# A change to a kernel

A Trainium2 kernel in raw Bass. Each change is traced through the code before it is run; then its result is given, and at the end why.

## The inputs

From the reference program:

~~~python
kernel_name = 'mk_seq_postln_d1_jaxref_r8_8f351b'
~~~

The reference program's inputs, by name, type and shape:

~~~text
L0_attn_x: float32 [8, 512, 128]
L0_attn_Wq: float32 [128, 1024]
L0_attn_Wk: float32 [128, 1024]
L0_attn_Wv: float32 [128, 1024]
L0_attn_Wo: float32 [1024, 128]
L0_attn_null_k: float32 [1, 16, 1, 64]
L0_attn_null_v: float32 [1, 16, 1, 64]
L0_attn_logit_scale: float32 [16]
L0_ffn_wg: float32 [32, 128]
L0_ffn_w1: float32 [32, 128, 128]
L0_ffn_w2: float32 [32, 128, 128]
L0_ffn_w3: float32 [32, 128, 128]
L0_ffn_sw1: float32 [128, 128]
L0_ffn_sw2: float32 [128, 128]
L0_ffn_sw3: float32 [128, 128]
~~~

## The kernel

This version passes the check below. Parts that the changes do not touch are left out, as marked.

~~~python
from contextlib import ExitStack
import concourse.bass as bass
from concourse import mybir
F32 = mybir.dt.float32
F16 = mybir.dt.float16
BF16 = mybir.dt.bfloat16
I32 = mybir.dt.int32
U32 = mybir.dt.uint32
ALU = mybir.AluOpType
ACT = mybir.ActivationFunctionType
AX = mybir.AxisListType.X
NB, T, C, H, D = 8, 512, 128, 16, 64
E, TOPK, NG = 32, 4, 8
N = NB * T
CAP = int(1.25 * N * TOPK / E)
NT = N // 128
ROW = 130
FAR = 1 << 20
EPS = 1e-5
NEG = -1e30
SPARE = 60000.0
OFF = [0, 512, 1024, 896]
LEN = [512, 384, 256, 128]
SEGS = [(0, 512, [0]), (512, 512, [1, 3]), (1024, 256, [2])]
BARE = (1, 2)
LM = 7
PBUF = 3
NVO_AT = 1
FR = 1024
F0 = 0
F1 = 0.85
HOLD = 4
KQ_AT = (-11, -10, -10, -9)
V_AT = (0, -1)
X_AT = (-24, -18, -4)
NULL_AT = 21
LATE = LM
NGP = 12
ND = 2
NE = E - ND
NA = 4
SHARED = -1
DENSE = ([(SHARED, b) for b in range(NB)] + [(d, b) for d in range(ND) for b in range(NB)]
         + [(ND + j, NB - 1) for j in range(NA)])
WEIGHTS = list(range(ND + NA))
SPLITS = [0, SHARED, *range(1, NA + ND)]
def set_of(d):
    return d if d == SHARED else NA + d if d < ND else d - ND
def expert(x_):
    return NE - NA + x_ if x_ < NA else x_ - NA
def before_in_batch(i):
    return max((k + 1 for k in range(i) if DENSE[k][1] == DENSE[i][1]), default=0)
PAUSES = (26, 12, 4, 9, 3, 5, 5, 7)
NH = 16 * NB
SPARE_AT = 0
EARLY = ((("max", 1, 2), ("pair", 1), ("project qk",), ("high qk",), ("max", 0, 1), ("copy qk",), ("place",),
# ... lines 57 to 59 left out
ORDER = (("max", 1, 2), ("take y",), ("place",), ("slow",), ("take y",), ("copy v",), ("project qk",), ("high p",),
# ... lines 61 to 77 left out
MAX_TILES = (((3, 0),), ((2, 0), (0, 384)))
class Count:
    def __init__(self, sem):
        self.sem, self.n = sem, 0
    def up(self, by=1):
        self.n += by
        return (self.sem, self.n)
class Line:
    def __init__(self, e):
        self.e, self.met = e, {}
    def wait_ge(self, sem, value):
        if sem is not None and self.met.get(sem.num, 0) < value:
            self.met[sem.num] = value
            self.e.wait_ge(sem, value)
def bank_for(half=None):
    return 7 if half is None else 6 + half
def columns(name, q, half=None):
    width = 128 if name in ("turn", "x1 turn", "r turn", "out") else 32
    if half is None:
        return slice(width * q, width * q + width)
    o = {"turn": 0, "out": 0, "r turn": 256, "x1 turn": 256, "gate": 0, "powers": 64, "places": 128}[name] + width * (q - 2 * half)
    return slice(o, o + width)
def span(half=None):
    return (0, 4) if half is None else (2 * half, 2 * half + 2)
def last_of(half):
    return half[0] if half else 1
def plan(count):
# ... lines 105 to 111 left out
    def step(*what):
        steps.append(what)
    def mark(name, *key, by, n=1):
        marks[(name, *key)] = c[by].up(n)
    taken, clock, free_at, free = False, 0, 0, ()
    def pause(n):
        until = clock + n
        while clock < until:
            yield
    def take():
        nonlocal taken
        while taken or clock < free_at:
            yield
        taken = True
    def release(*keys):
        nonlocal taken, free, free_at
        taken, free_at, free = False, clock + HOLD, keys
# ... lines 129 to 144 left out
    def x_transpose(b):
# ... lines 146 to 158 left out
        yield
        step("x split", b)
        mark("xh", b, by="c_am")
        mark("xl", b, by="c_dm")
        release(("xh", b), ("xl", b))
        yield
    def null_scores(b):
        yield from take()
        step("null scores", b, free)
        mark("ns_pe", b, by="c_pm")
        yield
        step("null copy", b)
        mark("ns", b, by="c_dm")
        release(("ns", b))
        yield
    pj_free, pj_use, hold = [()] * 4, 0, {}
    vcopies = []
    def proj_qk(u, kind, pp):
        nonlocal pj_use
        k = pj_use % 2
        pj_use += 1
        step("project qk", u, kind, pp, k, pj_free[k])
        pj_free[k] = None
        mark("pj", u, kind, pp, by="c_pj")
        hold[u, kind, pp] = k
    def proj_qk_high(u, kind, pp):
        step("high qk", u, kind, pp, hold[u, kind, pp])
        mark("hi", u, kind, pp, by="c_aj")
        if kind == "q" and pp == 1:
            mark("qdma", u, by=f"c_q{u % 4}", n=32 if u < 3 else 64)
        if u < 3 and kind == "k" and pp == 1:
            mark("kdma", u, by=f"c_k{u}", n=32)
# ... lines 191 to 211 left out
    def proj_v(u, half):
        nonlocal pj_use
        k = pj_use % 2
        pj_use += 1
        step("project v", u, half, k, pj_free[k])
        pj_free[k] = None
        mark("vproj", u, half, by="c_pj")
        vcopies.append((v_copy, (u, half, k)))
    def v_copy(u, half, k):
        step("copy v", u, half, k)
        mark("vh", u, half, by="c_aj")
        mark("vl", u, half, by="c_dj")
        pj_free[k] = (("vh", u, half), ("vl", u, half))
    mx_free, mx_base = {0: (("wqT", 0),), 1: (("wqT", 1),)}, {}
    def max_pair(n, part, base):
        mx_base[n, part] = base
        store = {0: st_free, 2: mx_free, 5: pj_free}[base]
        step("max pair", n, part, base, store[0] + store[1])
        mark("mx_pe", n, part, by="c_mx")
        store[0] = store[1] = None
    def max_bank(n, part):
        base = mx_base[n // 2 * 2, part]
        step("max", n, part, base)
        mark("mx", n, part, by="c_ttr", n=2 if part else 1)
        {0: st_free, 2: mx_free, 5: pj_free}[base][n % 2] = (("mx", n, part),)
# ... lines 237 to 257 left out
    def scores(n, seg):
        nonlocal st_use
        k = st_use % 2
        st_use += 1
        step("scores", n, seg, k, st_free[k])
        mark("st", n, seg, by="c_st")
        mark("exp", n, seg, by="c_exp")
        st_free[k] = (("exp", n, seg),)
    def high_p(n):
        step("high p", n)
        mark("hc", n, by="c_hc")
    def low_p(n):
        late = n >= NH - LATE
        step("late low p" if late else "low p", n)
        mark("lp", n, by="c_ll" if late else "c_lp")
    def values(n, qs):
        step("values", n, qs)
        mark("pv", n, by="c_pv")
    def take_y(n):
        step("take y 0", n)
        mark("y0", n, by="c_y")
        yield
        step("take y 1", n)
        mark("rd", n, by="c_y")
        yield
        step("take y 2", n)
        mark("y", n, by="c_y")
    def load_x(b):
        step("load x", b)
        mark("x_ld", b, by="c_x", n=16)
    def reload_x(b):
        step("reload x", b)
        mark("xr", b, by="c_xr", n=16)
# ... lines 291 to 327 left out
        def wait(k):
            if whole:
                yield from pause(PAUSES[k])
            else:
                yield
        def bank():
            if whole:
                yield from take()
            else:
                yield
        def unlock(*keys):
            if whole:
                release(*keys)
        def dv(name, by="c_dv"):
            step(name, b, *half)
            mark(name, b, *half, by=by)
        def payload(h):
            step("payload", b, h)
            mark("payx", b, h, by="c_aj")
            mark("payi", b, h, by="c_pg")
        def part(name, h):
            if whole or half == (h,):
                step(f"{name} {h}", b)
                mark(f"{name} {h}", b, by="c_dv")
# ... lines 352 to 471 left out
    def scatter():
        if not left and ready:
            b = ready.pop(0)
            left.extend((b, q, k) for q in range(4) for k in range(4))
        if left:
            b, q, k = left.pop(0)
            step("scatter", b, q, k)
            mark("scat", b, q // 2, by=("c_sc0", "c_sc")[q // 2], n=16)
    def fill_rows(i):
        step("fill", i)
        mark("filled", 0, by="c_fill", n=16)
    def x1_in(b):
        step("x1 split", b)
    def rows_in(x_):
        if x_ < NE:
            step("rows split", x_)
    def tell(*work):
        told = c["c_pe"].up()
        for k, (name, a) in enumerate(work):
            step(name, a, k == len(work) - 1)
            marks[name, a] = told
    def rows_out(x_):
        for k in range(5):
            step("rows out", x_, k)
    begun = []
    def hidden(x_):
        tell(("hidden", x_))
        step("silu", x_)
        step("times", x_)
    def piece_up():
        nonlocal piece
        if piece < len(DENSE):
            tell(("dense up", piece))
            step("dense silu", piece)
            step("dense times", piece)
            begun.append(piece)
            piece += 1
    def product(x_):
        ended = begun[:-1] if piece < len(DENSE) or len(begun) > 1 else begun[:]
        del begun[:len(ended)]
        for i in ended:
            tell(("dense down", i))
        tell(("product", x_))
        step("outs", x_)
        for i in ended:
            step("dense add", i)
        rows_out(x_)
    todo = {}
    def at(ms, fn, *args):
        todo.setdefault(ms, []).append((fn, args))
    for b in range(NB):
        o = 16 * b
        if b:
            at(o + X_AT[0], load_x, b)
        if b:
            at(o + X_AT[1] + (2 if b == 1 else 0), x_transpose, b)
        if b:
            at(o + X_AT[2], null_scores, b)
        at(o + 3, reload_x, b)
    for u in range(4 * NB):
        o = 4 * u
        ahead = KQ_AT if u != 2 else (-11, -11, -10, -9)
        if u:
            at(o + ahead[0], proj_qk, u, "k", 0)
            at(o + ahead[1], proj_qk, u, "k", 1)
            at(o + ahead[2], proj_qk, u, "q", 0)
            at(o + ahead[3], proj_qk, u, "q", 1)
        at(o + V_AT[0], proj_v, u, 0)
        at(o + V_AT[1], proj_v, u, 1)
    for i in range((E * CAP + N * TOPK) // FR):
        at(F0 + int(F1 * i), fill_rows, i)
    slow, quick, ys, outq = [], [], [], []
    last = last_unit()
    def place(*more):
        nonlocal clock
        clock += 1
        for gens in (quick, outq, *more):
            tick(gens)
    def tick(gens):
        while gens:
            try:
                next(gens[0])
                return
            except StopIteration:
                gens.pop(0)
    step("load x", 0)
    mark("x_ld", 0, by="c_x", n=16)
    step("setup")
    for _ in x_transpose(0):
        pass
    step("null turn")
    mark("null turned", 0, by="c_pm")
    step("scale q")
    step("null spread")
    mark("nb", 0, by="c_dm")
    step("split q")
    for pp in range(2):
        proj_qk(0, "k", pp)
    for pp in range(2):
        proj_qk_high(0, "k", pp)
    for pp in range(2):
        step("wq turn", pp)
        mark("wq turned", pp, by="c_pm")
        step("wq copy", pp)
        mark("wqT", pp, by="c_am")
    for pp in range(2):
        step("project qk", 0, "q", pp, 2 + pp, ())
        mark("pj", 0, "q", pp, by="c_pj")
        hold[0, "q", pp] = 2 + pp
    for pp in range(2):
        proj_qk_copy(0, "k", pp)
    for pp in range(2):
        proj_qk_high(0, "q", pp)
    for pp in range(2):
        proj_qk_copy(0, "q", pp)
        st_free[pp] = pj_free[2 + pp]
    step("split v")
    step("u product")
    mark("u pe", 0, by="c_pm")
    step("u split")
    mark("uh", 0, by="c_am")
    mark("ul", 0, by="c_dm")
    free_at = clock
    for _ in null_scores(0):
        pass
    for ms in range(-8, NH + 3):
        mine = todo.pop(ms, [])
        if ms == SPARE_AT:
            step("spare rows", 3)
        live, mlive = 0 <= ms < NH, 0 <= ms + LM < NH
        vlive, plive = 0 <= ms - 2 < NH, 0 <= ms - 1 < NH
        def pick(*fns):
            return [t for t in mine if t[0] in fns]
        def run(jobs):
            for fn, args in jobs:
                fn(*args)
        qk, vv = pick(proj_qk), pick(proj_v)
        vc, vcopies = vcopies, []
        run(pick(load_x, reload_x, fill_rows))
        if ms == NH - 3:
            for j in range(NA + ND):
                step("load set", j)
            for x_ in range(NA, NA + 4):
                step("load ring", x_)
            for x_ in range(NA):
                step("load rows", x_)
        if (ms + LM - 4) % 4 == 0 and 0 <= (ms + LM - 4) // 4 < 4 * NB:
            while quick:
                place(slow)
            quick.append(row_max((ms + LM - 4) // 4))
            if ms < 0:
                while quick:
                    place()
        if ms == NVO_AT:
            quick.append(gate_products())
        for fn, args in pick(x_transpose, null_scores):
            quick.append(fn(*args))
        if 0 <= ms - 3 < NH:
            ys.append(take_y(ms - 3))
        for name, *args in EARLY[ms % 2] if ms < 0 else (ORDER, ORDER2, ORDER3, ORDER4)[ms % 4]:
            if name == "scores" and live:
                scores(ms, *args)
            elif name == "values" and ms == NH + 1:
                if ("yc", 4 * NB - 1, 0) not in marks:
                    next(last)
                values(ms - 2, args)
            elif name in ("pair", "max") and args[name == "max"] == 2 and (ms + LM) % 4 < 2:
                continue
            elif name == "pair" and mlive:
                part, *base = args
                max_pair((ms + LM) // 2 * 2, part, *(base or [0 if ms < 0 and len(mx_base) % 2 else 2]))
            elif name == "max" and mlive:
                max_bank((ms + LM) // 2 * 2 + args[0], args[1])
            elif name == "values" and vlive:
                values(ms - 2, args)
            elif name == "high p" and plive:
                high_p(ms - 1)
            elif name == "low p" and plive:
                low_p(ms - 1)
            elif name == "take y":
                tick(ys)
            elif name == "copy v":
                run(vc)
            elif name == "project v":
                run(vv)
            elif name == "project qk":
                run(qk)
            elif name in ("high qk", "copy qk"):
                for fn, args in qk:
                    {"high qk": proj_qk_high, "copy qk": proj_qk_copy}[name](*args)
            elif name == "scatter":
                scatter()
            elif name == "place":
                place()
            elif name == "slow":
                place(slow, slow) if ms >= NH - 14 else place(slow)
        assert not ys
        if ms - 3 >= 0 and (ms - 3) % 4 == 3:
            u = (ms - 3) // 4
            if u < 4 * NB - 1:
                outq.append(unit_out(u))
                if u % 4 == 3:
                    slow.append(finish(u // 4))
    while outq or slow:
        place(slow)
    if ready and not left:
        scatter()
    while len(left) > 4:
        scatter()
    halves = [finish(NB - 1, 0), finish(NB - 1, 1)]
    def upto(half, stage, part=None):
        key = (stage, NB - 1) if part else (stage, NB - 1, half)
        while key not in marks:
            next(halves[half])
    next(last)
    upto(0, "power")
    next(last)
    upto(1, "stats 1", True)
    upto(0, "normalize")
    upto(1, "power")
    while left:
        scatter()
    upto(0, "x1t")
    upto(1, "normalize")
    upto(0, "payi")
    upto(1, "x1t")
    upto(0, "hot mask 0", True)
    upto(1, "payi")
    for half, gen in enumerate(halves):
        for _ in gen:
            pass
        left.extend((NB - 1, q, k) for q in range(*span(half)) for k in range(4))
        while left:
            scatter()
        if half == 0:
            step("set split", 0)
            rows_in(0)
    for _ in last:
        pass
    rows_in(1)
    step("set split", SHARED)
    x1_in(0)
    piece = 0
    hidden(0)
    step("set split", 1)
    rows_in(2)
    product(0)
    hidden(1)
    step("set split", 2)
    x1_in(1)
    splits = SPLITS[4:]
    forms = list(range(len(WEIGHTS)))
    for x_ in range(1, NE):
        rows_in(x_ + 2)
        if NA <= x_ + 2 < NE:
            step("ring split", x_ + 2)
        if NA <= x_ + 3 < NE:
            step("load rows", x_ + 3)
        piece_up()
        product(x_)
        if x_ + 1 < NE:
            hidden(x_ + 1)
        if NA + 4 <= x_ + 4 < NE:
            step("load ring", x_ + 4)
        if x_ + 1 < NB:
            x1_in(x_ + 1)
        for k in forms[0:2] if x_ > 1 else ():
            step("form", k)
            forms.remove(k)
        for j in splits[0:1]:
            step("set split", j)
        splits = splits[1:]
    assert piece == len(DENSE) and not begun and not forms and not splits
    return steps, marks, {name: x.sem for name, x in c.items()}
def build(nc, x, Wq, Wk, Wv, Wo, null_k, null_v, logit_scale, wg, w1, w2, w3, sw1, sw2, sw3, out):
    with ExitStack() as ctx:
        program(nc, ctx, x, Wq, Wk, Wv, Wo, null_k, null_v, logit_scale, wg, w1, w2, w3, sw1, sw2, sw3, out)
def program(nc, ctx, x, Wq, Wk, Wv, Wo, null_k, null_v, logit_scale, wg, w1, w2, w3, sw1, sw2, sw3, out):
    def sb(name, shape, dt):
        return ctx.enter_context(nc.sbuf_tensor(name, shape, dt))
    def sem(name):
        return ctx.enter_context(nc.semaphore(name))
    xe = nc.dram_tensor("xe_rows", (E * CAP, ROW), F32, kind="Internal").ap()
    y4 = nc.dram_tensor("y_rows", (N * TOPK, C), F32, kind="Internal").ap()
    K1 = sb("K1", [128, 4, 2, 2, 512], F16)
    K2 = sb("K2", [128, 4, 2, 2, 512], F16)
    Q1 = sb("Q1", [128, 4, 2, 2, 512], F16)
    Q2 = sb("Q2", [128, 4, 2, 2, 512], F16)
    KH = sb("KH", [128, 2, 512], F16)
    KL = sb("KL", [128, 2, 512], F16)
    QH = sb("QH", [128, 2, 512], F16)
    QL = sb("QL", [128, 2, 512], F16)
    VHF = sb("VH", [128, 2 * 4 * 4 * 65], F16)
    VH = VHF[:, :].rearrange("p (a b c d) -> p a b c d", a=2, b=4, c=4)
    VL = sb("VL", [128, 2, 4, 4, 64], F16)
    PF = sb("PF", [128, PBUF, 1280], F32)
    PH = sb("PH", [128, PBUF, 1280], F16)
    PL = sb("PL", [128, PBUF, 1280], F16)
    Y = sb("Y", [128, 2, 4, 256], F32)
    R = sb("R", [128, 2, 128], F32)
    BIG = sb("BIG", [128, 2816], F32)
    YT = BIG[:, 0:1024].rearrange("p (a n) -> p a n", a=2)
    RT = sb("RT", [128, 512], F32)
    WQH = sb("WQH", [128, 1024], F16)
    WQL = sb("WQL", [128, 1024], F16)
    WKH = sb("WKH", [128, 1024], F16)
    WKL = sb("WKL", [128, 1024], F16)
    WVH = sb("WVH", [128, 1024], F16)
    WVL = sb("WVL", [128, 1024], F16)
    UH = sb("UH", [128, 16], F16)
    UL = sb("UL", [128, 16], F16)
    WO = sb("WO", [128, 8, 128], F32)
    NVO = sb("NVO", [128, 128], F32)
    WGT = sb("WGT", [128, 32], F32)
    SW = sb("SW", [128, 3, 128], F32)
    X = sb("X", [128, 4, 128], F32)
    XR = sb("XR", [128, 4, 128], F32)
    XHL = sb("XHL", [128, 2, 1024], F16)
    X1 = sb("X1", [128, NT, 128], F32)
    X1T = sb("X1T", [128, 512], F32)
    PAY = sb("PAY", [128, 4, 4, ROW], F32)
    M0 = sb("M0", [128, 512], F32)
    JUNK = sb("JUNK", [128, 2, 512], F16)
    IDF = sb("IDF", [128, 128], F32)
    SPK = sb("SPK", [128, 128], F16)
    ID16 = sb("ID16", [128, 128], F16)
    LT = sb("LT", [128, 128], BF16)
    IDB = sb("IDB", [128, 128], BF16)
    LATER = sb("LATER", [128, 128], BF16)
    ONES = sb("ONES", [128, 128], BF16)
    MXV = sb("MXV", [128, 2, 4, 4, 4, 2], F32)
    NG16 = sb("NG16", [128, 2, 80], F16)
    NMD = sb("NMD", [128, 2, 4, 4], F32)
    PN = sb("PN", [128, 3, 4, 4], F32)
    MROW = sb("MROW", [4, 512], F16)
    D4 = sb("D4", [128, 2, 4], F32)
    RD = sb("RD", [128, 2, 4, 4], F32)
    XA = sb("XA", [128, 2, 4, 128], F32)
    ST6 = sb("ST6", [128, 4, 6], F32)
    MV = sb("MV", [128, 4, 2], F32)
    VE = sb("VE", [128, 4], F32)
    RS = sb("RS", [128, 4], F32)
    NME = sb("NME", [128, 4], F32)
    SH1 = sb("SH1", [128, 4], F32)
    MHALF = sb("MHALF", [128, 4], F32)
    IO32 = sb("IO32", [128, 32], F32)
    EACH = IO32[:, :].unsqueeze(1).broadcast_to((128, 4, 32))
    LG = sb("LG", [128, 4, 32], F32)
    LMX = sb("LMX", [128, 4], F32)
    EX = sb("EX", [128, 4, 32], F32)
    SM = sb("SM", [128, 4], F32)
    GM = sb("GM", [128, 4, 8], F32)
    G8 = sb("G8", [128, 4, 8], F32)
    DROP = sb("DROP", [128, 4, 8], F32)
    MS = sb("MS", [128, 4, 32], F32)
    V8 = sb("V8", [128, 4, 8], F32)
    I8 = sb("I8", [128, 4, 8], U32)
    IFA = sb("IFA", [128, NT, 4], F32)
    SW4 = sb("SW4", [128, 4], F32)
    SWE = sb("SWE", [128, 4], F32)
    RW = sb("RW", [128, 4], F32)
    OH = sb("OH", [128, 4, 4, 32], BF16)
    MASK = sb("MASK", [128, 4, 32], BF16)
    BASE = sb("BASE", [128, 2, 32], F32)
    POS = sb("POS", [128, 4, 32], F32)
    PO = sb("PO", [128, 4, 4, 32], F32)
    PK = sb("PK", [128, 4, 4], F32)
    OV = sb("OV", [128, 4, 4], F32)
    DF = sb("DF", [128, 4, 4], F32)
    DEST = sb("DEST", [128, 4, 4], I32)
    LS = sb("LS", [128, 3, 16], F32)
    SB2 = sb("SB2", [128, 3, 44], F32)
    KW = sb("KW", [128, NT, 4], F32)
    KP = sb("KP", [128, 2, NT, 4], F32)
    GATE = sb("GATE", [128, 8, 5], F32)
    PLACE = sb("PLACE", [128, 8, 5], I32)
    GW = sb("GW", [128, ND, NT], F32)
    GA = sb("GA", [128, NA, 4], F32)
    PS = ctx.enter_context(nc.psum_tensor("PS", [128, 8, 512], F32))
    XH, XL = XHL[:, :, 0:512], XHL[:, :, 512:1024]
    XS = BIG[:, 1024:1536].bitcast(F16)
    STG16 = BIG[0:16, 2560:2816]
    spare = BIG[:, 2048:2560]
    NKB, NVB = spare[:, 0:128], spare[:, 128:256]
    WGS = spare[0:32, 256:384]
    NKC = STG16[:, 0:256].rearrange("p (a b) -> p a b", a=2)
    steps, marks, s = plan(lambda name: Count(sem(name)))
    def at(*key):
        if key in marks:
            return marks[key]
        assert key[1] < 0, key
        return None, 0
    s_zero, s_const, s_k2z, s_k2 = sem("s_zero"), sem("s_const"), sem("s_k2z"), sem("s_k2")
    s_pay0, s_fill, s_dz0, s_ls, s_ls8, s_wqs = (sem(n) for n in ("s_pay0", "s_fill", "s_dz0", "s_ls", "s_ls8", "s_wqs"))
    s_wh, s_wl = sem("s_wh"), sem("s_wl")
    l_wk, l_wq, l_ls, l_nc, l_wv, l_wo, l_wg, l_sw = (
        sem(n) for n in ("l_wk", "l_wq", "l_ls", "l_nc", "l_wv", "l_wo", "l_wg", "l_sw"))
    s_ve0, s_rs0 = sem("s_ve0"), sem("s_rs0")
    HIGH = {"k": 1, "q": 2, "v": 3}
    l_xt, s_rh, s_rl, s_xh, s_xl = [sem(f"l_xt{i}") for i in range(3)], sem("s_rh"), sem("s_rl"), sem("s_xh"), sem("s_xl")
    l_w, l_xe = [sem(f"l_w{i}") for i in range(4)], [sem(f"l_xe{i}") for i in range(6)]
    s_gp = sem("s_gp")
    l_xa, l_y4 = [sem(f"l_xa{i}") for i in range(NB)], [sem(f"l_y4{i}") for i in range(NB + 1)]
    s_ys, s_out = [sem(f"s_ys{i}") for i in range(4)], [sem(f"s_out{i}") for i in range(NB + 1)]
    s_wsh, s_wsl, s_sil, s_hs, s_oc = (
        sem(n) for n in ("s_wsh", "s_wsl", "s_sil", "s_hs", "s_oc"))
    s_sh, s_sl = sem("s_sh"), sem("s_sl")
    l_set = [sem(f"l_set{j}") for j in range(NA + ND)]
    s_pair, s_add, s_ve, s_rs, s_nb, s_x2 = (sem(n) for n in ("s_pair", "s_add", "s_ve", "s_rs", "s_nb", "s_x2"))
    s_acc, s_xy = sem("s_acc"), sem("s_xy")
    s_kp, s_gw = sem("s_kp"), sem("s_gw")
    s_dsil, s_dh, s_dacc = (sem(n) for n in ("s_dsil", "s_dh", "s_dacc"))
    LAST = 4 * NB - 1
    x_b = x.rearrange("b (q p) c -> b p q c", p=128)
    def parts_of(name, b, half=None):
        if b < NB - 1:
            return ((name, b),)
        return tuple((name, b, h) for h in (0, 1) if half in (None, h))
    pay_rows = PAY[:, :, :, :].rearrange("p a b r -> p (a b) r")
    STG = X1[:, :, :].rearrange("p a b -> p (a b)")
    wq_f, wk_f, wv_f = STG[:, 0:1024], STG[:, 1024:2048], STG[:, 2048:3072]
    wqs, wqT = BIG[:, 0:1024], BIG[:, 1024:2048]
    MISC = PS[:, 7, :]
    nkb3 = NKB[:, :].rearrange("p (k h) -> p k h", k=8)
    nvb3 = NVB[:, :].rearrange("p (k h) -> p k h", k=8)
    mrows = MISC[0:4, 0:256].bitcast(F16)
    mwide = MISC[0:68, 0:256].bitcast(F16)
    def negated(u):
        return NG16[:, u % 2, 0:16].rearrange("p (q h) -> p q h", q=4)
    acc = PS[:, 4, 0:260].rearrange("p (q d) -> p q d", q=4)
    def ratios(b):
        return R[:, b % 2, 0:64].rearrange("p (q h) -> p q h", q=4)
    def null_of(u):
        b, g = divmod(u, 4)
        return MXV[:, b % 2, :, g, :, 1]
    def weights_of(kind):
        return {"k": (WKH, WKL), "q": (WQH, WQL), "v": (WVH, WVL)}[kind]
    def bare(j):
        return PF[:, j % 3, 512 * (j // 3 % 2):512 * (j // 3 % 2) + 512]
    def bank_of_proj(k):
        return PS[:, (5, 6, 0, 1)[k], :]
    def flat(t):
        return t[:, :, :, :, :].rearrange("p a b c d -> p (a b c d)").bitcast(F32)
    ph1, ph3, ph4, ph2 = flat(K1), flat(K2), flat(Q1), flat(Q2)
    X1TA = ph3.bitcast(F16).rearrange("p (b w n) -> p b w n", b=NB, w=2)
    EW = ph1[:, 0:1536].rearrange("p (s w n) -> p s w n", s=4, w=3)
    HS = ph1[:, 1536:2816].rearrange("p (s n) -> p s n", s=2)
    XS16 = ph1[:, 2816:4096].bitcast(F16).rearrange("p (s w n) -> p s w n", s=2, w=2)
    DSIL = PF[:, 2, 0:1024].rearrange("p (s n) -> p s n", s=2)
    DH = ph4[:, 3072:4096].rearrange("p (s n) -> p s n", s=2)
    XE = ph2[:, 0:3900].rearrange("p (s k r) -> p s k r", s=6, k=5)
    XT = PL[:, :, :].rearrange("p s (w n) -> p s w n", w=2)
    X1S = PH[:, :, 0:1024].rearrange("p s (w n) -> p s w n", w=2)
    SIL = Y[:, :, :, :].rearrange("p s a b -> p s (a b)")
    def rows_of(x_):
        o = 640 * ((x_ + 2) % 4)
        return BIG[:, o:o + 640].rearrange("p (k n) -> p k n", k=5)
    xe_e = xe.rearrange("(e k p) r -> e p k r", e=E, k=5)
    def words(t):
        return t.rearrange("p a n -> p (a n)").bitcast(F32) if len(t.shape) == 3 else t.bitcast(F32)
    def three_of(t):
        return t.rearrange("p (m n) -> p m n", m=3)
    def split_of(t):
        return t.bitcast(F16).rearrange("p (w n) -> p w n", w=2)
# ... lines 936 to 939 left out
    def unit_done(u):
        return tuple(("st", 4 * u + 3, seg) for seg in range(3))
    all_done = (("pv", NH - 1), ("y", NH - 1))
    projected = tuple(("pj", LAST, kind, pp) for kind in "kq" for pp in range(2))
    SETS = ([(three_of(ph4[:, 640 * j:640 * j + 384]), split_of(ph4[:, 640 * j + 384:640 * j + 640]), unit_done(LAST - 1))
# ... lines 945 to 950 left out
    EWS = [split_of(t[:, o:o + 256]) for t in (wqh, wql) for o in (0, 256)]
    SWS = JUNK[:, 0, :].rearrange("p (w n) -> p w n", w=2)
    PSF = PS[:, :, :].rearrange("p b n -> p (b n)")
    def out_of(k):
        return PS[:, 3 + k // 4, 128 * (k % 4):128 * (k % 4) + 128]
    def gate_of(d, n0, n1):
        return GW[:, d, n0:n1] if d < ND else GA[:, d - ND, n0 - NT + 4:n1 - NT + 4]
    BUF = [t[:, h:h + 2048] for t in (ph3, ph2, ph4, ph1) for h in (0, 2048)]
    ACC = PF[:, :, 0:1024].rearrange("p s (a n) -> p s a n", a=2)
    y4_b = y4.rearrange("(b p f) c -> b p (f c)", b=NB, p=128)
    out_b = out.rearrange("b (q p) c -> b p q c", p=128)
    def flat32(t, n):
        return t[:, :, :].rearrange("p a b -> p (a b)").bitcast(F32)[:, 0:n]
    ot = (flat32(PH, 1536), BIG[:, 0:2560])
    def result_of(i):
        t, k = (ot[0], i % 8) if i % 8 < 3 else (ot[1], i % 8 - 3)
        return t[:, 512 * k:512 * k + 512].rearrange("p (q c) -> p q c", q=4)
    PR = flat32(PL, 1536).rearrange("p (s q c) -> p s q c", s=3, q=4)
    def stats(k3):
        t = SB2[:, k3, :]
        return (t[:, 0:24].rearrange("p (q s) -> p q s", q=4), t[:, 24:32].rearrange("p (q s) -> p q s", q=4),
                t[:, 32:36], t[:, 36:40], t[:, 40:44])
    def sums_of(b, i):
        return ACC[:, b % 3, i, :].rearrange("p (q c) -> p q c", q=4)
    def y_of(b):
        return BUF[b].rearrange("p (q k c) -> p q k c", q=4, k=4)
    parts = [(b, 0, 4) for b in range(NB - 1)] + [(NB - 1, 0, 2), (NB - 1, 2, 4)]
    def powers(*half):
        if not half:
            return EX[:, :, :]
        return PS[:, bank_for(*half), 64:128].rearrange("p (q e) -> p q e", e=32)
    def tensor(e):
        w = Line(e)
        def bank_free(keys):
            for key in keys:
                w.wait_ge(*at(*key))
        def three(out, halves, m, x_of, free):
            high, low = halves[:, 0, 128 * m:128 * m + 128], halves[:, 1, 128 * m:128 * m + 128]
            for o, n in free:
                e.matmul(out(o, n), high, x_of(0, o, n), start=True, stop=False)
                e.matmul(out(o, n), high, x_of(1, o, n), start=False, stop=False)
            for o, n in free:
                i = e.matmul(out(o, n), low, x_of(0, o, n), start=False, stop=True)
            return i
        def hidden(x_, tell):
            w.wait_ge(l_xt[x_ % 3], 16 * (x_ // 3 + 1))
            if x_ < NA:
                halves = SETS[x_][1]
                w.wait_ge(s_sh, SPLITS.index(x_) + 1)
                w.wait_ge(s_sl, SPLITS.index(x_) + 1)
            else:
                halves = EWS[(x_ - NA) % 4]
                w.wait_ge(s_wsh, x_ - NA + 1)
                w.wait_ge(s_wsl, x_ - NA + 1)
            w.wait_ge(s_sil, x_)
            w.wait_ge(s_hs, x_)
            if x_ == 0:
                for seg in range(3):
                    w.wait_ge(*at("exp", NH - 1, seg))
                    for n in (NH - 2, NH - 1):
                        w.wait_ge(*at("mx", n, seg))
            rows = lambda k, o, n: XT[:, x_ % 3, k, o:o + n]
            three(lambda o, n: PSF[:, o:o + n], halves, 0, rows, ((512, 128),))
            three(lambda o, n: PSF[:, 896 + o:896 + o + n], halves, 1, rows, ((0, 128),))
            three(lambda o, n: PSF[:, o:o + n], halves, 0, rows, ((0, 512),))
            i = three(lambda o, n: PSF[:, 896 + o:896 + o + n], halves, 1, rows, ((128, 512),))
            if tell:
                i.then_inc(s["c_pe"], 1)
        def product(x_, tell):
            if x_ < NA:
                w2_x = SETS[x_][0][:, 2, :]
                w.wait_ge(l_set[x_], 48)
            else:
                w2_x = EW[:, (x_ - NA) % 4, 2, :]
                w.wait_ge(l_w[(x_ - NA) % 4], 48 * ((x_ - NA) // 4 + 1))
            w.wait_ge(s_hs, x_ + 1)
            for tiles in (0, 1, 2, 3), (4,):
                w.wait_ge(s_oc, 5 * (x_ - 1) + tiles[-1] + 1)
                if x_ == 0 and tiles == (4,):
                    w.wait_ge(*at("y", NH - 1))
                for k in tiles:
                    i = e.matmul(out_of(k), HS[:, x_ % 2, k * 128:(k + 1) * 128], w2_x, start=True, stop=True)
            if tell:
                i.then_inc(s["c_pe"], 1)
        def up_weights(d):
            return SWS if d == SHARED else SETS[set_of(d)][1]
        def down_weights(d):
            return SW[:, 2, :] if d == SHARED else SETS[set_of(d)][0][:, 2, :]
        def dense_up(i, tell):
            d, b = DENSE[i]
            w.wait_ge(s_sh, SPLITS.index(set_of(d)) + 1)
            w.wait_ge(s_sl, SPLITS.index(set_of(d)) + 1)
            w.wait_ge(l_xa[b], 16)
            w.wait_ge(s_dh, i)
# ... lines 1045 to 1065 left out
        for name, *a in steps:
# ... lines 1067 to 1298 left out
            elif name == "places":
# ... lines 1300 to 1316 left out
                i.then_inc(s["c_pm"], 1)
            elif name == "hidden":
                hidden(*a)
            elif name == "product":
                product(*a)
# ... lines 1322 to 1325 left out
        def begin(i):
            b, q0, q1 = parts[i]
            w.wait_ge(s_oc, 5 * NE)
            w.wait_ge(s_hs, NE)
            w.wait_ge(s_dacc, len(DENSE))
            w.wait_ge(s_acc, 2 * (i - 8) + 1)
            e.matmul(PS[:, i % 8, 0:128 * (q1 - q0)], IDF[:, :],
                     X1[:, 4 * b + q0:4 * b + q1, :].rearrange("p q c -> p (q c)"), start=True, stop=False)
# ... lines 1334 to 1342 left out
    def scalar(e):
        w = Line(e)
        def silu(x_):
            w.wait_ge(*at("hidden", x_))
            w.wait_ge(s_hs, x_ - 1)
            if x_ == 0:
                w.wait_ge(*at("yT", LAST - 1, 1))
            if x_ == 1:
                w.wait_ge(*at("yT", LAST, 2))
            e.activation(SIL[:, x_ % 2, 0:640], PSF[:, 0:640], ACT.Silu).then_inc(s_sil, 1)
        def outs(y_):
            w.wait_ge(s_gp, y_ + 1)
            w.wait_ge(s_ys[y_ % 4], 80 * (y_ // 4))
            if y_ == 0:
                w.wait_ge(*at("xh", NB - 1))
            if y_ == 2:
                w.wait_ge(*at("wo", LAST, 1))
            w.wait_ge(*at("product", y_))
            for k in range(5):
                e.activation(rows_of(y_)[:, k, :], out_of(k), ACT.Copy, scale=GATE[:, y_ % 8, k:k + 1]).then_inc(s_oc, 1)
        def high_weights(x_):
            r = x_ - NA
            w.wait_ge(l_w[r % 4], 48 * (r // 4 + 1))
            w.wait_ge(*at("hidden", x_ - 4 if r >= 4 else -1))
            for key in projected:
                w.wait_ge(*at(*key))
            e.activation(EWS[r % 4][:, 0, :], EW[:, r % 4, 0:2, :].rearrange("p m n -> p (m n)"), ACT.Copy).then_inc(s_wsh, 1)
        def high_set(j):
            if j == SHARED:
                w.wait_ge(l_sw, 48)
                w.wait_ge(*at("ng", LAST))
            else:
                w.wait_ge(l_set[j], 48)
                for key in SETS[j][2]:
                    w.wait_ge(*at(*key))
            t, halves = (SW, SWS) if j == SHARED else SETS[j][0:2]
            e.activation(halves[:, 0, :], t[:, 0:2, :].rearrange("p m n -> p (m n)"), ACT.Copy).then_inc(s_sh, 1)
        def dense_silu(i):
            w.wait_ge(*at("dense up", i))
            w.wait_ge(s_dh, i - 1)
            if i == 0:
                w.wait_ge(*at("lp", NH - 3))
            e.activation(DSIL[:, i % 2, :], PS[:, 5, :], ACT.Silu).then_inc(s_dsil, 1)
        for name, *a in steps:
            if name == "setup":
# ... lines 1388 to 1390 left out
                e.activation(WKH[:, :], wk_f, ACT.Copy).then_inc(s_wh, 1)
            elif name == "split q":
                w.wait_ge(s_wqs, 1)
                e.activation(WQH[:, :], wqs, ACT.Copy).then_inc(s_wh, 1)
            elif name == "split v":
                w.wait_ge(l_wv, 16)
                e.activation(WVH[:, :], wv_f, ACT.Copy).then_inc(s_wh, 1)
            elif name == "wq copy":
                half, = a
                w.wait_ge(*at("wq turned", half))
                e.activation(wqT[:, half * 512:(half + 1) * 512], PS[:, 2 + half, :], ACT.Copy).then_inc(s["c_am"], 1)
            elif name == "u split":
                w.wait_ge(*at("u pe", 0))
                e.activation(UH[:, :], PS[:, 4, 0:16], ACT.Copy).then_inc(s["c_am"], 1)
# ... lines 1405 to 1412 left out
            elif name == "wg copy":
                w.wait_ge(*at("wg turned", 0))
                e.activation(WGT[:, :], MISC[:, 0:32], ACT.Copy).then_inc(s["c_am"], 1)
            elif name == "x split":
                b, = a
                w.wait_ge(*at("xT_pe", b))
# ... lines 1419 to 1515 left out
            elif name == "payload":
# ... lines 1517 to 1524 left out
                i.then_inc(s["c_aj"], 1)
            elif name == "x1 split":
                b, = a
                for key in parts_of("normalize", b):
# ... lines 1529 to 1531 left out
                e.activation(X1S[:, b % 3, 0, :], X1[:, 4 * b:4 * b + 4, :].rearrange("p q c -> p (q c)"),
                             ACT.Copy).then_inc(s_xh, 1)
            elif name == "rows split":
                x_, = a
                w.wait_ge(l_xe[x_ % 6], 16 * (x_ // 6 + 1))
# ... lines 1537 to 1539 left out
                e.activation(XS16[:, x_ % 2, 0, :].rearrange("p (k n) -> p k n", k=5), XE[:, x_ % 6, :, 0:128],
                             ACT.Copy).then_inc(s_rh, 1)
            elif name == "set split":
                high_set(*a)
            elif name == "ring split":
                high_weights(*a)
            elif name == "silu":
# ... lines 1547 to 1560 left out
    def vector(e):
# ... lines 1562 to 1565 left out
        def chosen(b):
            return IFA[:, 4 * b:4 * b + 4, :]
        def logits(*half):
            return PS[:, bank_for(*half), 0:64 if half else 128].rearrange("p (q e) -> p q e", e=32)
        def hot_mask(q):
            with nc.allow_low_precision(reason="sums of four zeros and ones, at most 1"):
                return e.tensor_reduce(MASK[:, q, :], OH[:, q, :, :].rearrange("p k e -> p e k"), AX, ALU.add)
        def low_weights(x_):
            r = x_ - NA
            w.wait_ge(s_wsh, r + 1)
            w.wait_ge(l_w[r % 4], 48 * (r // 4 + 1))
            w.wait_ge(*at("hidden", x_ - 4 if r >= 4 else -1))
            e.tensor_tensor(EWS[r % 4][:, 1, :], EW[:, r % 4, 0:2, :].rearrange("p m n -> p (m n)"), EWS[r % 4][:, 0, :],
                            ALU.subtract).then_inc(s_wsl, 1)
        def low_set(j):
            w.wait_ge(s_sh, SPLITS.index(j) + 1)
            w.wait_ge(*((l_sw, 48) if j == SHARED else (l_set[j], 48)))
            t, halves = (SW, SWS) if j == SHARED else SETS[j][0:2]
            e.tensor_tensor(halves[:, 1, :], t[:, 0:2, :].rearrange("p m n -> p (m n)"), halves[:, 0, :],
                            ALU.subtract).then_inc(s_sl, 1)
        def times(x_):
            w.wait_ge(*at("hidden", x_))
            w.wait_ge(s_sil, x_ + 1)
            w.wait_ge(*at("product", x_ - 2))
            if x_ == 0:
                for key in unit_done(LAST - 1):
                    w.wait_ge(*at(*key))
            e.tensor_tensor(HS[:, x_ % 2, :], PSF[:, 896:1536], SIL[:, x_ % 2, 0:640], ALU.mult).then_inc(s_hs, 1)
        def form_weights(k):
            d = WEIGHTS[k]
            for b in range(NB):
                for key in parts_of("kept", b) + parts_of("index float", b):
                    w.wait_ge(*at(*key))
            n0, number = (0, NE + d) if d < ND else (NT - 4, expert(d - ND))
            w.wait_ge(s_gw, k)
            e.scalar_tensor_tensor(out=KP[:, k % 2, n0:, :], in0=IFA[:, n0:, :], scalar=float(number), in1=KW[:, n0:, :],
                                   op0=ALU.is_equal, op1=ALU.mult).then_inc(s_kp, 1)
            w.wait_ge(s_kp, k + 1)
            e.tensor_reduce(gate_of(d, n0, NT), KP[:, k % 2, n0:, :], AX, ALU.add).then_inc(s_gw, 1)
        def dense_times(i):
            w.wait_ge(*at("dense up", i))
            w.wait_ge(s_dsil, i + 1)
            w.wait_ge(*at("dense down", i - 2))
            if i == 0:
                for key in unit_done(LAST):
                    w.wait_ge(*at(*key))
            e.tensor_tensor(DH[:, i % 2, :], PS[:, 6, :], DSIL[:, i % 2, :], ALU.mult).then_inc(s_dh, 1)
        def before_in_batch(i):
            return max((k + 1 for k in range(i) if DENSE[k][1] == DENSE[i][1]), default=0)
# ... lines 1615 to 1632 left out
        for name, *a in steps:
# ... lines 1634 to 1648 left out
            elif name == "scale q":
                w.wait_ge(s_ls8, 1)
                w.wait_ge(l_wq, 16)
                e.tensor_tensor(wqs.rearrange("p (h d) -> p h d", h=16), wq_f.rearrange("p (h d) -> p h d", h=16),
                                LS[:, 2, :].unsqueeze(2).broadcast_to((128, 16, 64)), ALU.mult).then_inc(s_wqs, 1)
            elif name == "split q":
                w.wait_ge(s_wh, 2)
                w.wait_ge(s_wqs, 1)
                e.tensor_tensor(WQL[:, :], wqs, WQH[:, :], ALU.subtract).then_inc(s_wl, 1)
            elif name == "split v":
                w.wait_ge(s_wh, 3)
                w.wait_ge(l_wv, 16)
                e.tensor_tensor(WVL[:, :], wv_f, WVH[:, :], ALU.subtract).then_inc(s_wl, 1)
            elif name == "null spread":
# ... lines 1663 to 1668 left out
                i.then_inc(s["c_dm"], 1)
            elif name == "u split":
                w.wait_ge(*at("u pe", 0))
                w.wait_ge(*at("uh", 0))
                e.tensor_tensor(UL[:, :], PS[:, 4, 0:16], UH[:, :], ALU.subtract).then_inc(s["c_dm"], 1)
            elif name == "x split":
                b, = a
                w.wait_ge(*at("xT_pe", b))
# ... lines 1677 to 1960 left out
            elif name == "shift":
# ... lines 1962 to 1965 left out
                e.scalar_tensor_tensor(out=SH1[:, q], in0=MV[:, q, 0], scalar=-1.0, in1=RS[:, q], op0=ALU.mult,
                                       op1=ALU.mult).then_inc(s["c_ps"], 1)
            elif name == "x1 split":
                b, = a
                w.wait_ge(s_xh, b + 1)
# ... lines 1971 to 1973 left out
                e.tensor_tensor(X1S[:, b % 3, 1, :], X1[:, 4 * b:4 * b + 4, :].rearrange("p q c -> p (q c)"),
                                X1S[:, b % 3, 0, :], ALU.subtract).then_inc(s_xl, 1)
            elif name == "rows split":
                x_, = a
                w.wait_ge(l_xe[x_ % 6], 16 * (x_ // 6 + 1))
# ... lines 1979 to 1983 left out
                e.tensor_tensor(XS16[:, x_ % 2, 1, :].rearrange("p (k n) -> p k n", k=5), XE[:, x_ % 6, :, 0:128],
                                XS16[:, x_ % 2, 0, :].rearrange("p (k n) -> p k n", k=5), ALU.subtract).then_inc(s_rl, 1)
            elif name == "set split":
                low_set(*a)
            elif name == "ring split":
                low_weights(*a)
            elif name == "times":
# ... lines 1991 to 2024 left out
    def gpsimd(e):
        w = Line(e)
        last_xe, last_y4 = e.to_reg(NE * CAP - 1), e.to_reg(N * TOPK - 1)
        last_xe7 = e.to_reg((NE - NA) * CAP - 1)
        zeros = M0[:, 0:64].bitcast(F16)
        def spare_rows(k):
            kt = K2[:, k, :, :, :].rearrange("p b c (i d) -> p (b c i) d", d=128)
            qt = Q2[:, k, :, :, :].rearrange("p b c (i d) -> p (b c i) d", d=128)
            e.affine_select(out=kt, in_=SPK[:, :].unsqueeze(1).broadcast_to((128, 16, 128)), compare_op=ALU.is_ge, fill=0.0,
                            base=0, pattern=[[0, 16], [0, 128]], channel_multiplier=0)
            e.affine_select(out=qt, in_=zeros.unsqueeze(1).broadcast_to((128, 16, 128)), compare_op=ALU.is_ge, fill=-SPARE,
                            base=0, pattern=[[0, 16], [1, 128]], channel_multiplier=-1).then_inc(s_k2, 1)
        def weigh(i):
            n = parts[i][2] - parts[i][1]
            _, _, ve, rs, _ = stats(i % 3)
            w.wait_ge(s_ve, i + 1)
            e.tensor_tensor(rs[:, 0:n], ve[:, 0:n], MHALF[:, 0:n], ALU.pow).then_inc(s_rs, 1)
        for name, *a in steps:
# ... lines 2043 to 2121 left out
            elif name == "scatter":
# ... lines 2123 to 2128 left out
                e.indirect_dma_start(
                    out=xe[:, :] if b < NB - 1 else xe[0:(NE - NA) * CAP, :],
                    out_offset=bass.IndirectOffsetOnAxis(ap=DEST[:, q, k:k + 1], axis=0),
                    in_=PAY[:, q, k, :], in_offset=None, bounds_check=last_xe if b < NB - 1 else last_xe7,
# ... lines 2133 to 2142 left out
        for i, (b, q0, q1) in enumerate(parts):
            w.wait_ge(l_y4[i], 16)
            w.wait_ge(s_acc, 2 * (i - 3) + 1)
            w.wait_ge(s_hs, NE)
            e.tensor_tensor(PR[:, i % 3, 0:q1 - q0, :], y_of(b)[:, q0:q1, 2, :], y_of(b)[:, q0:q1, 3, :],
                            ALU.add).then_inc(s_pair, 1)
# ... lines 2149 to 2151 left out
    def sync(e):
        w = Line(e)
        A, B = slice(0, 64), slice(64, 128)
        def rest_k(u):
            w.wait_ge(s_k2, u + 1)
            w.wait_ge(*at("cp", u, "k", 0))
            w.wait_ge(*at("cp", u, "k", 1))
            for dst, dp, ab, src in ((K1, B, 0, KL), (K1, A, 1, KL), (K2, A, 0, KH), (K2, A, 1, KH)):
                e.dma_start(dst[dp, u, ab, :, :].rearrange("p a t -> p (a t)"),
                            src[(A, B)[ab], :, :].rearrange("p a t -> p (a t)")).then_inc(s[f"c_k2{u}"], 16)
        def rest_q(u):
            for dp, ab in ((B, 0), (A, 1)):
                e.dma_start(Q1[dp, u, ab, :, :].rearrange("p a t -> p (a t)"),
                            QH[(A, B)[ab], :, :].rearrange("p a t -> p (a t)")).then_inc(s[f"c_r{u}"], 16)
        def load_ring(x_):
            r = x_ - NA
            if r < 4:
                for key in unit_done(LAST - 1):
                    w.wait_ge(*at(*key))
            else:
                w.wait_ge(*at("product", x_ - 4))
            for m, src in enumerate((w1, w3, w2)):
                e.dma_start(EW[:, r % 4, m, :], src[expert(x_)]).then_inc(l_w[r % 4], 16)
        def load_rows(x_):
            b = NB - 1 if x_ >= NA else NB - 2
            for key in unit_done(LAST - 1 if x_ < 4 else LAST):
                w.wait_ge(*at(*key))
            w.wait_ge(*at("scat", b, 0))
            w.wait_ge(*at("scat", b, 1))
            if x_ >= 6:
                w.wait_ge(s_rh, x_ - 5)
                w.wait_ge(s_rl, x_ - 5)
                w.wait_ge(s_gp, x_ - 5)
            e.dma_start(XE[:, x_ % 6, :, :], xe_e[expert(x_)]).then_inc(l_xe[x_ % 6], 16)
        for name, *a in steps:
# ... lines 2187 to 2222 left out
            elif name == "high qk" and a[1] == "q" and a[2] == 1:
# ... lines 2224 to 2227 left out
                A, B = slice(0, 64), slice(64, 128)
# ... lines 2229 to 2233 left out
            elif name == "high qk" and a[0] < 3 and a[1:3] == ["k", 1]:
# ... lines 2235 to 2237 left out
                A, B = slice(0, 64), slice(64, 128)
# ... lines 2239 to 2241 left out
            elif name in ("copy qk", "bare qk") and a[2] == 1:
# ... lines 2243 to 2256 left out
                A, B = slice(0, 64), slice(64, 128)
# ... lines 2258 to 2264 left out
            elif name == "max row":
# ... lines 2266 to 2270 left out
                if u == 0:
# ... lines 2272 to 2274 left out
                    for sq, ab in ((A, 0), (B, 1)):
                        e.dma_start(Q2[A, 1, ab, :, :].rearrange("p a t -> p (a t)"),
                                    QL[sq, :, :].rearrange("p a t -> p (a t)")).then_inc(s["c_r1"], 16)
            elif name == "x1 split":
                b, = a
                w.wait_ge(s_xh, b + 1)
# ... lines 2281 to 2283 left out
                e.dma_start_transpose(X1TA[:, b, :, :].rearrange("p w (q r) -> p (w q) r", r=128),
                                      X1S[:, b % 3, :, :].rearrange("p w n -> p (w n)")).then_inc(l_xa[b], 16)
            elif name == "rows split":
                x_, = a
                w.wait_ge(s_rh, x_ + 1)
                w.wait_ge(s_rl, x_ + 1)
                w.wait_ge(*at("pv", NH - 1))
                w.wait_ge(*at("hidden", x_ - 3))
                e.dma_start_transpose(XT[:, x_ % 3, :, :].rearrange("p w (k r) -> p (w k) r", r=128),
                                      XS16[:, x_ % 2, :, :].rearrange("p w n -> p (w n)")).then_inc(l_xt[x_ % 3], 16)
            elif name == "load set":
                j, = a
                for key in SETS[j][2]:
                    w.wait_ge(*at(*key))
                for m, src in enumerate((w1, w3, w2)):
                    e.dma_start(SETS[j][0][:, m, :], src[expert(j) if j < NA else NE + j - NA]).then_inc(l_set[j], 16)
            elif name == "load ring":
                load_ring(*a)
            elif name == "load rows":
                load_rows(*a)
        for i, (b, q0, q1) in enumerate(parts):
            for k in range(4):
                w.wait_ge(s_ys[k], 80 * len(range(k, NE, 4)))
            w.wait_ge(s_oc, 5 * NE)
            w.wait_ge(s_dacc, len(DENSE))
            f = slice(512 * q0, 512 * q1)
# ... lines 2310 to 2317 left out
    def _(e):
        tensor(e)
    @block.scalar
    def _(e):
        scalar(e)
    @block.vector
    def _(e):
        vector(e)
    @block.gpsimd
    def _(e):
        gpsimd(e)
    @block.sync
    def _(e):
        sync(e)
_INS = ['L0_attn_x', 'L0_attn_Wq', 'L0_attn_Wk', 'L0_attn_Wv', 'L0_attn_Wo', 'L0_attn_null_k', 'L0_attn_null_v',
        'L0_attn_logit_scale', 'L0_ffn_wg', 'L0_ffn_w1', 'L0_ffn_w2', 'L0_ffn_w3', 'L0_ffn_sw1', 'L0_ffn_sw2',
        'L0_ffn_sw3']
def kernel(**inputs):
# ... lines 2336 to 2341 left out
    for name in _INS:
        a = _np.ascontiguousarray(inputs[name])
        arrays[f"in_{name}_dram"] = a
        args.append(nc.dram_tensor(f"in_{name}_dram", a.shape, _mybir.dt.from_np(a.dtype), kind="ExternalInput").ap())
    args.append(nc.dram_tensor("out_0_dram", (8, 512, 128), _mybir.dt.float32, kind="ExternalOutput").ap())
# ... lines 2347 to 2350 left out
~~~

## The check

Each version is built for the chip and then run in the instruction-level simulator with its race detector on. The run must end, and the outputs must be finite and agree with the reference within bounds. A version can fail by a data race, a semaphore race, a deadlock, NaN or inf, wrong values, a read of memory that it has not written, or a refusal by the build. The simulator fills memory that was never written with NaN and refuses most reads of bytes that still belong to an earlier tile.

## Change 1, to the kernel above

~~~diff
--- before.py
+++ after.py
@@ -715,22 +715,25 @@
     hidden(0)
     step("set split", 1)
     rows_in(2)
+    hidden(1)
     product(0)
-    hidden(1)
     step("set split", 2)
+    rows_in(3)
     x1_in(1)
-    splits = SPLITS[4:]
+    hidden(2)
+    step("set split", 3)
+    splits = SPLITS[5:]
     forms = list(range(len(WEIGHTS)))
     for x_ in range(1, NE):
-        rows_in(x_ + 2)
-        if NA <= x_ + 2 < NE:
-            step("ring split", x_ + 2)
         if NA <= x_ + 3 < NE:
             step("load rows", x_ + 3)
+        rows_in(x_ + 3)
+        if NA <= x_ + 3 < NE:
+            step("ring split", x_ + 3)
         piece_up()
         product(x_)
-        if x_ + 1 < NE:
-            hidden(x_ + 1)
+        if x_ + 2 < NE:
+            hidden(x_ + 2)
         if NA + 4 <= x_ + 4 < NE:
             step("load ring", x_ + 4)
         if x_ + 1 < NB:
~~~

### Trace

1. The hunk, in diff order.
 - `hidden(1)` moves ahead of `product(0)`. It touches PSF banks 0 to 2, SIL[1], HS[1], s_sil, s_hs and c_pe.
 - `rows_in(3)` joins the prologue: XE[3], XS16[1], XT[0], s_rh, s_rl, l_xt[0].
 - `hidden(2)` and `set split 3` join the prologue, and `splits` becomes `SPLITS[5:]`: SIL[0], HS[0], s_sh, s_sl.
 - In the loop, `load rows x_+3` comes before row work. `rows_in` and `ring split` move from x_+2 to x_+3 (XE, XS16, XT, EWS).
 - After `product(x_)`, `hidden(x_+2)` replaces `hidden(x_+1)`.

2. Coverage of each index. Hidden runs 0, 1, 2 in the prologue, 3 at x_=1, 16 at x_=14 and 29 at x_=27; x_=28 and 29 add none. Rows split runs 0 to 3, then 4 at x_=1 and 29 at x_=26. Ring split runs 4 to 29. `rows_in` is bounded by `if x_ < NE`. Products are 0, then 1 to 29. Nothing is dropped or doubled.

3. Is the order of SPLITS kept? `SPLITS = [0, -1, 1, 2, 3, 4, 5]`. The steps issued are 0, SHARED, 1, 2, 3, then 4 at x_=1 and 5 at x_=2. Position equals `SPLITS.index(j)`, so `w.wait_ge(s_sh, SPLITS.index(x_) + 1)` names the right increment. hidden(3) needs 5, and the fifth split is in the prologue. The final `not splits` assertion holds. `high_set` still waits `l_set[3]` and every key of `SETS[3][2]`, so the earlier position does not shorten its protection.

4. Can hidden(1) before product(0) deadlock? Tensor hidden(1) waits `s_sil` 1 and `s_hs` 1. silu(0) and times(0) wait on hidden(0), and times(0) asks for `at("product", -2)`, a null key. product(0) then needs s_hs 1, already reached. hidden(2) needs s_hs 2; times(1) asks for product(-1), null. times(2) waits product(0), which is ahead of hidden(2) on TensorE. At x_=1: product(1), then hidden(3) needing s_hs 3 from times(2). At x_=14: hidden(16) needs times(15), which waits product(13), issued at x_=13. At x_=27: hidden(29) needs times(28), which waits product(26). No cycle.

5. Is HS overrun, now that two hidden results are outstanding? HS has two slots. times(x) writes HS[x%2] after `w.wait_ge(*at("product", x_ - 2))`, the last reader of that slot. product(x) waits `s_hs, x_ + 1`. At x_=1, HS[1] holds 1 and HS[0] holds 2; times(3) waits for product(1). Exactly two slots are needed, and that wait guards them.

6. SIL and PSUM. silu(x) waits `s_hs, x_ - 1`, so times(x-2) has read SIL[x%2]. silu(1) keeps its wait on `yT LAST, 2`. PSF 0:640 and 896:1536 lie in banks 0, 1, 2; hidden(x) waits s_sil x and s_hs x, so both readers of x-1 have finished. times waits `s_sil, x_ + 1`, so ScalarE and VectorE do not read shared bank 1 together. Product writes banks 3 and 4, guarded by `s_oc`; product(0) keeps its y wait for bank 4, and hidden(0)'s mx waits still precede it for bank 3. No bank collision arises, which the Trainium skill's PSUM page describes per bank and quadrant.

7. XT, three slots. The transpose of x waits `at("hidden", x_ - 3)`. Row 3 waits hidden(0), row 4 at x_=1 waits hidden(1), and row 17 at x_=14 waits hidden(14), told at x_=12. All are earlier steps. The same wait separates the shared uses of l_xt[x%3], since hidden(x-3) has consumed the earlier count. Transposes all stay on SP, so no second transpose stream appears.

8. XS16, two slots. The guards in scalar and vector "rows split" are partly left out. Relative to hidden the position is unchanged: rows x still comes after hidden(x-2) and before hidden(x-1). A guard on either l_xt of x-2 or hidden(x-2) refers to earlier work, so it can be met.

9. XE and load rows. Sync now issues load rows 4, then waits for s_rh 5 to transpose row 4. ScalarE's row split waits `l_xe[4]` 16, which sync has already issued. load rows 6 at x_=3 needs s_rh, s_rl and s_gp at 1; row 29 at x_=26 needs 24. Row splits up to x_+2 precede it in steps. The lead of the load shrinks to none, costing time only. The last batch's scatter waits remain in `load_rows`, and rows 0 to 3 keep their old load.

10. The ring. EWS[r%4] for x is rewritten after `hidden` x-4. ring split 8 comes at x_=5 and waits 96 on l_w[0]; load ring 8 is issued at the end of x_=4 and waits product(4), already issued. EW itself is guarded by product(x-4), which reads w2; that product also follows hidden(x-4), which waited s_wsh and s_wsl. hidden(8) falls at x_=6, after ring split 8. At the end, ring split 29 at x_=26 follows load ring 29 at x_=25. Closed, including both increments sharing one l_w semaphore.

11. Do GATE and PLACE, eight slots, survive one more row of lead? The code that fills them is left out. If filled at rows split, row x+3 at iteration x replaces row x-5. Printed `outs(x-1)` waits `s_ys[y_ % 4], 80 * (y_ // 4)`, meaning rows out of x-5 has completed. The steps of rows out for x-1 lie ahead of row x+3; their gpsimd waits are not visible. For row 8 at x_=5, PLACE[0] belongs to row 0, and outs(4) waits s_ys[0] at 80. The distance fits eight slots, though the final guard is unseen.

12. Dense work and outputs. `piece_up` stays before product, and dense down still precedes product in `product`. Piece 0 at x_=1 uses x1_in(0); piece 1 at x_=2 uses x1_in(1), in the prologue. Sets 4 and 5 split sooner than before, while piece 8 first needs set 4 at x_=9. `outs(0)` now follows silu(1) on ScalarE; silu(1) waits hidden(1), which does not need product(0), so there is no cycle. rows_of reuse is guarded by s_ys.

13. Does a reader take "hidden x+1" as proof of product x? Printed uses of the hidden mark protect XT and EWS only, both read by hidden itself. EW and HS use the product mark. `tell` regenerates c_pe counts in the new order, so marks follow the real order.

14. Weighing. No fault was found. The riskiest new access is times(x+2) writing HS while product(x) may still be reading, closed by `w.wait_ge(*at("product", x_ - 2))`. The leftover risk is the unseen XS16 and GATE/PLACE guards, whose distances fit. The forecast is a pass.

Verdict before the run: it passes the check (chance of passing: 86 in 100).

### Result

The version passed the check.

## Why change 1 passed

A near version deadlocked:

~~~text
DeadlockException: Deadlock detected!
simulate(): machine quiescent with 5 timeline(s) still parked — deadlock:
  Core 0: PE waits for ACT, ACT waits for PE.
  Core 0: PE is stuck at I-9815 (EventSemaphore, just before kernel.py:992): s_sh (Sem227) is 4 and must be >= 5. ACT I-13375 (Activation, kernel.py:1381) would add 1, but comes 3 instructions after I-13371, where ACT is stuck; 2 more instructions would add to it.
  Core 0: ACT is stuck at I-13371 (EventSemaphore, just before kernel.py:1354): c_pe (Sem139) is 6 and must be >= 7. PE I-9828 (Matmult, kernel.py:995) would add 1, but comes 13 instructions after I-9815, where PE is stuck; 109 more instructions would add to it.
[cut]
~~~

From that version to this one:

~~~diff
--- before.py
+++ after.py
@@ -722,5 +722,6 @@
     x1_in(1)
     hidden(2)
-    splits = SPLITS[4:]
+    step("set split", 3)
+    splits = SPLITS[5:]
     forms = list(range(len(WEIGHTS)))
     for x_ in range(1, NE):
~~~

The tightest place is hidden(3). With hidden issued two rows ahead, it comes at x_ = 1, right after product(1). It runs `w.wait_ge(s_sh, SPLITS.index(x_) + 1)`, which asks for 5, since 3 stands at index 4 of SPLITS. The prologue splits 0, SHARED, 1, 2 and, by `step("set split", 3)`, 3. ScalarE therefore reaches the fifth increment before silu(3), and `SPLITS[5:]` leaves 4 and 5 for the loop.

The near version lacks that step and keeps `SPLITS[4:]`, so split 3 falls at the end of x_ = 1, after hidden(3) and silu(3). Its message shows PE with s_sh at 4, needing 5. ACT needs c_pe at 7: hidden 0, hidden 1, product 0, hidden 2, dense up 0 and product 1 make 6, and hidden(3) is the seventh. ACT is thus in silu(3)'s `w.wait_ge(*at("hidden", x_))`, ahead of the split that PE awaits. Each engine blocks its own queue. The rule comes from the code's step order, and the message confirms the cycle.

HS stays sound because times(x) waits `at("product", x_ - 2)`.

The trace in hindsight. The forecast was right. Step 3 decided it: "hidden(3) needs 5, and the fifth split is in the prologue" is the very count that the near version misses. Steps 4 and 5 correctly close the HS reuse.

Step 13 is false in "protect XT and EWS only": silu and times also wait `at("hidden", x_)`, for PSF, and silu's wait is where ACT stuck in the near run. Its conclusion about product stands.

Steps 8 and 11 rested on left-out guards of XS16, GATE and PLACE, and step 9 partly on the unseen increments of s_gp. The pass settles those doubts for the simulator only; a chip run is not run.

To carry over. When a software pipeline issues a consumer one stage earlier, recount each cumulative semaphore it waits on, and check that the producing step precedes, on its own engine's queue, any step that waits for that consumer.
